# A change to a kernel

A Trainium2 kernel in raw Bass. Each change is traced through the code before it is run; then its result is given, and at the end why.

## The inputs

The reference program's inputs, by name, type and shape:

~~~text
x: float32 [625, 512]
src: int32 [10000]
dst: int32 [10000]
edge_attr_64: float32 [10000, 64]
edge_weight: float32 [10000]
node_vec1: float32 [625, 1]
L0_gnn_W_e: float32 [8, 512, 64]
L0_gnn_W_r: float32 [8, 512, 64]
L0_gnn_a: float32 [8, 320]
L0_ffn_w_gate: float32 [1408, 512]
L0_ffn_w_up: float32 [1408, 512]
L0_ffn_w_down: float32 [512, 1408]
L1_gnn_Wm: float32 [512, 256]
L1_gnn_bm: float32 [256]
L1_gnn_W1: float32 [512, 128]
L1_gnn_b1: float32 [128]
L1_gnn_gamma: float32 [128]
L1_gnn_beta: float32 [128]
L1_gnn_W2: float32 [128, 512]
L1_gnn_b2: float32 [512]
L1_ffn_gate_w: float32 [512, 8]
L1_ffn_W1: float32 [8, 512, 64]
L1_ffn_W2: float32 [8, 64, 512]
L1_ffn_W3: float32 [8, 512, 64]
L2_gnn_Ws: float32 [3, 576, 512]
L2_gnn_bs: float32 [3, 512]
L2_gnn_gammas: float32 [3, 512]
L2_gnn_betas: float32 [3, 512]
L2_ffn_Wg: float32 [512, 8]
L2_ffn_W1: float32 [8, 512, 64]
L2_ffn_b1: float32 [8, 64]
L2_ffn_W2: float32 [8, 64, 512]
L2_ffn_b2: float32 [8, 512]
L3_gnn_f_w1: float32 [64, 16]
L3_gnn_f_b1: float32 [16]
L3_gnn_f_w2: float32 [16, 16]
L3_gnn_f_b2: float32 [16]
L3_gnn_s1_w: float32 [4, 16, 512]
L3_gnn_s1_b: float32 [4, 512]
L3_gnn_b1_w: float32 [4, 16, 512]
L3_gnn_b1_b: float32 [4, 512]
L3_gnn_wq: float32 [4, 512, 512]
L3_gnn_bq: float32 [4, 512]
L3_gnn_wk: float32 [4, 512, 512]
L3_gnn_bk: float32 [4, 512]
L3_gnn_wv: float32 [4, 512, 512]
L3_gnn_bv: float32 [4, 512]
L3_gnn_wo: float32 [4, 512, 512]
L3_gnn_bo: float32 [4, 512]
L3_gnn_s2_w: float32 [4, 16, 512]
L3_gnn_s2_b: float32 [4, 512]
L3_gnn_b2_w: float32 [4, 16, 512]
L3_gnn_b2_b: float32 [4, 512]
L3_gnn_m_w1: float32 [4, 512, 512]
L3_gnn_m_b1: float32 [4, 512]
L3_gnn_m_w2: float32 [4, 512, 512]
L3_gnn_m_b2: float32 [4, 512]
L3_ffn_gate_w: float32 [8, 512]
L3_ffn_biases: float32 [8]
L3_ffn_w1: float32 [8, 512, 1024]
L3_ffn_w3: float32 [8, 512, 1024]
L3_ffn_w2: float32 [8, 1024, 512]
L3_ffn_sw1: float32 [512, 1024]
L3_ffn_sw3: float32 [512, 1024]
L3_ffn_sw2: float32 [1024, 512]
~~~

## The kernel

This version passes the check below. Parts that the changes do not touch are left out, as marked.

~~~python
# ... lines 1 to 4 stand in the diff
F32, F32R, BF16, I16, I32, U32 = (mybir.dt.float32, mybir.dt.float32r, mybir.dt.bfloat16,
                                  mybir.dt.int16, mybir.dt.int32, mybir.dt.uint32)
ALU, ACT, AX = mybir.AluOpType, mybir.ActivationFunctionType, mybir.AxisListType
N, E, D = 625, 10000, 512
P, NT = 125, 5
ET = E // P
GROUPS = ET // 4
CHUNKS = GROUPS // 2
PAIR_ROWS = 128 * 3053
K4 = D // 128
HEADS0, DH0 = 8, 64
HEADS3 = 4
BLOCKS = 4
FREQS = 32
NEG = -1.0e30
BANK = 512
MAIN, TAIL = BANK, N - BANK
MAGIC = 12582912.0
STEPS = 10
MARKS = ET // STEPS
# ... lines 25 to 39 left out
C_END = C_SEL + D
R_BM, R_B1, R_G1, R_BE1, R_B2, R_G2, R_BE2, R_FB1 = 0, 256, 384, 512, 640, 1152, 2688, 4224
# ... lines 42 to 82 stand in the diff
def groups_of(u):
    return ([(j, c, WIDTHS[u]) for j in range(2) for c in range(K4)]
# ... lines 85 to 120 left out
        self.ap, self.filled, self.taken = ap, filled, taken
class Slots:
    def __init__(self, slots, tally):
        self.slots, self.tally, self.turn = slots, tally, {"T": 0, "W": 0, "N": 0}
# ... lines 125 to 131 stand in the diff
        for kind, n in kinds.items():
            for _ in range(n):
# ... lines 134 to 140 stand in the diff
    def passing(name, shape, dt=F32):
        with nc.sbuf_tensor(name, shape, dt) as t:
            return t
    def sem(name):
        return ctx.enter_context(nc.semaphore(name))
# ... lines 146 to 150 left out
    with ctx:
        X = sb("X", [128, NT, D])
        Y = sb("Y", [128, NT, D])
        HRT_LOW = passing("HRT_LOW", [128, 4, N + 1], F32R)
        XT = sb("XT", [128, K4 * N + 4])[:, 0:K4 * N].rearrange("p (c n) -> p c n", c=K4)
        with nc.sbuf_tensor("WR_left", [128, 2 * K4 * D], F32):
            LEFT = passing("LEFT", [128, 2, 2, 4, P], F32R)
        WR = sb("WR", [128, 2, 3, K4 * D])
        XG = passing("XG", [128, SLOTS_X, D])
        CNT_ROWS = sb("CNT", [128, NT, N])
        CNT = CNT_ROWS[0:P, :, :]
        MASK_FLAT = sb("MASK", [P, NT * N + 1], BF16)
        MASK = MASK_FLAT[:, 0:NT * N].rearrange("p (a b) -> p a b", a=NT)
        CWP = MASK_FLAT[:, 0:4 * ET].rearrange("p (e c) -> p e c", c=4)
        G_ROWS = sb("G", [128, NT, N])
        G = G_ROWS[0:P, :, :]
# ... lines 167 to 171 left out
        MODW = sb("MODW", [128, 4, D])
        BR = sb("BR", [128, 3, D])
        CS = sb("CS", [128, C_END])
        PC = sb("PC", [128, 3 * K4 * BLOCKS])
# ... lines 176 to 178 left out
        ONES = sb("ONES", [128, 128])
        HALF = sb("HALF", [P, 1])
        ST = sb("ST", [P, NT, 6])
        MV = sb("MV", [P, NT, 2])
        VE = sb("VE", [P, NT])
        RSTD = sb("RSTD", [P, NT])
        SM = sb("SM", [P, 64])
        DEN = sb("DEN", [P, 2, 4, NT])
# ... lines 187 to 189 left out
        TW = sb("TW", [P, NT, 6])
# ... lines 191 to 199 left out
        NODE = sb("NODE", [P, 2, NT])
# ... lines 201 to 208 left out
        HM = sb("HM", [P, 2, 4, HEADS0])
# ... lines 210 to 212 left out
        UVT = sb("UVT", [128, 3, 4 * HEADS0])
        HT_, XL_, PT_, KT_, V_, PR_ = 0, 2500, 5060, 8185, 10745, 13305
# ... lines 215 to 223 left out
        ctx.enter_context(nc.sbuf_tensor("AR_rest", [128, PR_ + R_END], F32))
        def view(at, parts, *shape, dt=F32):
# ... lines 226 to 237 left out
        HT = view(HT_, 128, K4, N)
# ... lines 239 to 244 stand in the diff
        ROWS = view(PR_, P, R_END)
        HOT = [HOT0, HOT1]
        IDB = [view(12696 + 2000 * b, 128, 2, 1000, dt=I32) for b in range(2)]
# ... lines 248 to 273 left out
        SUMS_IN = [MODW[0:P, 1:4, :].rearrange("p a b -> p (a b)")[:, 0:2 * N].rearrange(
# ... lines 275 to 319 left out
        ID = CS[:, C_ID:C_ID + 128]
        SEL = CS[0:8, C_SEL:C_SEL + D]
        def wm(s, j, n=D):
            return WR[:, s, j, :].rearrange("p (c n) -> p c n", c=K4)[:, :, 0:n]
        PS = ctx.enter_context(nc.psum_tensor("PS", [128, 8 * BANK], F32))
        slots = {}
        for kind, at, size in (("T", 0, BANK), ("W", 2 * BANK, 2 * BANK), ("N", 6 * BANK, BANK)):
# ... lines 327 to 333 left out
        loaded = [sem("weights_in_0"), sem("weights_in_1")]
        rows_in, edge_in = sem("rows_in"), [sem(f"edge_in_{b}") for b in range(4)]
        modw_in, br_in, mod2_in, br2_in, noise_in = map(sem, ("modw_in", "br_in", "mod2_in", "br2_in", "noise_in"))
        weights_used = sem("weights_used")
        vector_step = sem("vector_step")
        start_done = sem("pool_constants")
        var_ready, rstd_ready = sem("var_ready"), sem("rstd_ready")
        y_ready = sem("y_ready")
# ... lines 342 to 345 left out
        diff_filled, diff_taken, score_ready = sem("diff_filled"), sem("diff_taken"), sem("score_ready")
# ... lines 347 to 363 left out
        heads_turned, heads_taken = sem("heads_turned"), sem("heads_taken")
# ... lines 365 to 374 stand in the diff
        spare_in = [sem(f"spare_weights_in_{r}") for r in range(RING)]
# ... lines 376 to 386 left out
        normed_before = []
# ... lines 388 to 393 stand in the diff
            j = of % 3
            eng.wait_ge((gate_filled, up_filled, unit_done)[j], done)
        block = ctx.enter_context(nc.Block())
        def loads(sp):
# ... lines 398 to 402 left out
            batch = [0]
            def load(mats):
                k = batch[0]
                batch[0] += 1
                if k >= 2:
                    sp.wait_ge(weights_used, k - 1)
                for dst, src in mats:
                    sp.dma_start(dst, src).then_inc(loaded[k % 2], 16)
                    landed[k % 2] += 16
            def mat(s, j, name, at=None):
                src = a[name] if at is None else a[name][at]
                return WR[:, s, j, :], src
# ... lines 415 to 488 left out
            load([(WR[:, 0, 0, 0:K4 * 256], a["Wm"]), (WR[:, 0, 1, 0:K4 * 128], a["W1"]),
                  (WR[:, 0, 2, 0:D], a["W2"])])
            load([mat(1, j, x) for j, x in enumerate(("e_W1", "e_W3", "e_W2"))])
            load([mat(0, j, "Wtop", j) for j in range(3)])
# ... lines 493 to 508 stand in the diff
            for q in range(4):
                sp.dma_start(x_slots[512 * q:512 * (q + 1), :].rearrange("(p s) d -> p s d", p=128),
# ... lines 511 to 533 stand in the diff
                elif m == 3:
                    sp.wait_ge(weights_used, k1)
                elif m == 6:
# ... lines 537 to 540 left out
            def shared_weights(u):
                for j, x in enumerate(("x_a", "x_b", "x_c")):
                    m = matrix_of((SHARED_0, SHARED_1)[u], j)
                    landed_in = matrix(m)
                    sp.dma_start(RING_W[m % RING], a[x][2 * EXPERTS + u]).then_inc(landed_in, 16)
            def expert_weights(e, u):
                for j, x in enumerate(("x_a", "x_b", "x_c")):
                    m = matrix_of(unit_of(e, u), j)
                    landed_in = matrix(m)
                    sp.dma_start(RING_W[m % RING], a[x][2 * e + u]).then_inc(landed_in, 16)
            def slot_rows(b):
                lo, hi = SLOT_LOADS[b], SLOT_LOADS[b + 1]
# ... lines 553 to 568 left out
        def _(sp):
# ... lines 570 to 575 left out
        def _(pe):
            n = Tally("pe")
            psum = Slots(slots, n)
            mm = nc.tensor.matmul
            def fill(kind):
                s, _, before = psum.next(kind)
                if before is not None:
                    pe.wait_ge(s.taken, before)
                return s
            def weights(s, mats):
                pe.wait_ge(loaded[s], n.add(loaded[s], 16 * mats))
            def weights_done():
                pe.drain().then_inc(weights_used, 1)
            def wide(s, parts, terms, lhs, rhs):
                for c0, c1 in ((0, MAIN), (MAIN, N)):
                    for k in range(terms):
                        last = mm(s.ap[0:parts, c0:c1], lhs(k), rhs(k)[:, c0:c1],
                                  start=(k == 0), stop=(k == terms - 1))
                last.then_inc(s.filled, 1)
            def narrow(s, cols, pairs):
                for k, (lhs, rhs) in enumerate(pairs):
                    last = mm(s.ap[0:P, 0:cols], lhs, rhs, start=(k == 0), stop=(k == len(pairs) - 1))
# ... lines 598 to 615 stand in the diff
                        pe.wait_ge(s.taken, n.now(s.filled))
            def project_wide(w, m):
                s = fill("W")
                wide(s, 128, K4, lambda k: w[:, k, 128 * m:128 * (m + 1)], lambda k: XT[:, k, :])
                return s, n.now(s.filled)
# ... lines 621 to 628 left out
            def project_narrow(w, t, cols=D, extra=()):
                s = fill("N")
                narrow(s, cols, list(extra) + [(XT[:, k, tile(t)], w[:, k, 0:cols]) for k in range(K4)])
# ... lines 632 to 925 left out
            pe.wait_ge(s.taken, n.now(s.filled))
# ... lines 927 to 930 left out
            def modulation(t):
                s = fill("W")
                for q in range(2):
                    last = mm(s.ap[0:P, D * q:D * (q + 1)], CONDR[:, tile(t)], MODR[:, q, :],
                              start=True, stop=True)
# ... lines 936 to 997 stand in the diff
                return PS[0:rows, BANK * b:BANK * b + cols]
# ... lines 999 to 1089 left out
        def _(act):
# ... lines 1091 to 1093 left out
            def take(kind):
                s, k, _ = psum.next(kind)
                act.wait_ge(s.filled, k)
                return s
            def tile(t):
                return slice(P * t, P * (t + 1))
# ... lines 1100 to 1106 left out
            def transpose_y():
                for t in range(NT):
                    s = take("T")
                    fn(XT[:, :, tile(t)], s.ap[:, 0:4 * P].rearrange("p (c n) -> p c n", c=K4), ACT.Copy)\
                        .then_inc(s.taken, 1)
# ... lines 1112 to 1335 left out
            for t in range(NT):
                s, k, _ = psum.next("N")
# ... lines 1338 to 1352 left out
            fn(ZC, s.ap[0:16, 0:N], ACT.Silu, bias=FW[0:16, 144:145]).then_inc(s.taken, 1)
            s = take("W")
            act.wait_ge(emb_ready, 2)
            fn(COND4[:, :], s.ap[:, 0:N], ACT.Identity, bias=FB2[:, 0:1]).then_inc(s.taken, 1)
            act.wait_ge(s.taken, n.now(s.filled))
            fn(CONDR[:, :], COND4[:, :], ACT.Copy).then_inc(cond_rounded, 1)
            psum.align()
# ... lines 1360 to 1409 stand in the diff
            def bank(b, rows, cols=D):
                return PS[0:rows, BANK * b:BANK * b + cols]
            def turned_copy(n, dst, rows):
                act.wait_ge(turned, n + 1)
                fn(dst[:, :, 0:rows], bank(n % 2, 128, K4 * rows).rearrange("p (c n) -> p c n", c=K4),
                   ACT.Copy).then_inc(turned_taken, 1)
# ... lines 1416 to 1441 left out
        def _(pool):
# ... lines 1443 to 1455 left out
            def inverse_roots(tiles=range(NT)):
                for t in tiles:
                    pool.wait_ge(var_ready, n.add(var_ready))
                    g.tensor_tensor(RSTD[:, t:t + 1], VE[:, t:t + 1], HALF[:, :], ALU.pow)\
                        .then_inc(rstd_ready, 1)
            inverse_roots()
            pool.wait_ge(arow_in, 96)
            pool.wait_ge(loaded[0], 32)
# ... lines 1464 to 1466 left out
            def add_sums(m):
# ... lines 1468 to 1473 left out
                g.indirect_dma_start(
# ... lines 1475 to 1485 stand in the diff
            for m in range(ET + LEAD):
# ... lines 1487 to 1497 left out
            def counted(k):
                pool.wait_ge(slope_ready, k + 1)
                g.tensor_tensor(SP0[k % 4], SP0[k % 4], CNT[:, k // HEADS0, :], ALU.mult).then_inc(counted_ready, 1)
            pool.wait_ge(sums_merged, NT)
            ahead = signed(0)
# ... lines 1503 to 1531 left out
            for l in range(3):
                inverse_roots()
            inverse_roots()
            inverse_roots()
# ... lines 1536 to 1552 stand in the diff
                for r in range(2):
                    g.indirect_dma_start(
                        out=x_slots, out_offset=bass.IndirectOffsetOnAxis(
                            ap=PIDX[:, NT * r + t:NT * r + t + 1], axis=0),
                        in_=Y[0:P, t, :], in_offset=None).then_inc(slots_written, 16)
# ... lines 1558 to 1577 left out
        def _(dve):
# ... lines 1579 to 1581 left out
            def take(kind):
                s, k, _ = psum.next(kind)
                dve.wait_ge(s.filled, k)
                return s
            def step(ins):
                ins.then_inc(vector_step, 1)
                dve.wait_ge(vector_step, n.add(vector_step))
# ... lines 1589 to 1602 stand in the diff
                dve.wait_ge(rstd_ready, n.add(rstd_ready))
                return v.tensor_scalar(dst, src, MV[:, t, 0:1], RSTD[:, t:t + 1], ALU.subtract, ALU.mult)
            def norm_y(t):
                norm(t, Y[0:P, t, :], X[0:P, t, :]).then_inc(y_ready, 1)
                n.add(y_ready)
            def followed(first, second):
                for t in range(NT + 1):
                    if t < NT:
                        first(t)
                    if t:
                        second(t - 1)
            def add_to_stream(t, s, scalar=None, dst=X):
                if scalar is None:
                    v.tensor_tensor(dst[0:P, t, :], s.ap[0:P, :], dst[0:P, t, :], ALU.add)\
                     .then_inc(s.taken, 1)
                else:
                    v.scalar_tensor_tensor(dst[0:P, t, :], s.ap[0:P, :], scalar, dst[0:P, t, :],
                                           ALU.mult, ALU.add).then_inc(s.taken, 1)
                dve.wait_ge(s.taken, n.now(s.filled))
# ... lines 1622 to 1896 left out
            def ffn_unit(chunks=K4, scaled=None, scalar=None, after=None, between=lambda: None):
                for m in range(chunks):
                    s, k, _ = psum.next("W")
# ... lines 1900 to 1902 left out
                    v.tensor_tensor(HT[:, m, :], SG[m % 2], b.ap[:, 0:N], ALU.mult).then_inc(b.taken, 1)
# ... lines 1904 to 1907 left out
                if scaled:
                    dve.wait_ge(b.taken, n.now(b.filled))
                    psum.skip(T=NT)
                    for m in range(chunks):
                        c = take("W")
                        v.tensor_tensor(HT[:, m, :], HT[:, m, :], c.ap[:, 0:N], ALU.mult).then_inc(c.taken, 1)
                def added(t):
                    add_to_stream(t, take("N"), None if scalar is None else scalar(t))
                    if after is not None:
# ... lines 1917 to 1923 stand in the diff
            psum.skip(T=NT)
            step(v.tensor_reduce(TW[:, :, 0], G[:, :, :], AX.X, ALU.add))
# ... lines 1926 to 1938 left out
            def hidden(t):
# ... lines 1940 to 1951 left out
            def added(t):
                s, z = take("N"), ROW[t % 2]
                v.tensor_tensor(z, s.ap[0:P, :], ROWS[:, R_B2:R_B2 + D], ALU.add).then_inc(s.taken, 1)
                dve.wait_ge(relu_ready, n.add(relu_ready))
                step(v.tensor_tensor(X[0:P, t, :], X[0:P, t, :], z, ALU.add))
                stats(t, X[0:P, t, :])
# ... lines 1958 to 1989 left out
            def normed(t):
                norm(t, XL[:, t, :], X[0:P, t, :]).then_inc(layer_ready, 1)
# ... lines 1992 to 1996 left out
            def relu_normed(t, l):
# ... lines 1998 to 2001 left out
                if l < 2:
                    v.tensor_scalar(z, z, 0.0, None, ALU.max).then_inc(layer_ready, 1)
# ... lines 2004 to 2016 stand in the diff
                psum.skip(W=K4)
                followed(summed, lambda t: relu_normed(t, l))
            followed(lambda t: stats(t, X[0:P, t, :]), norm_y)
# ... lines 2020 to 2024 left out
            def hidden_inputs(t):
                s = take("N")
                for i in range(2):
                    last = v.scalar_tensor_tensor(GE[t % 2][i], s.ap[0:P, :], TW[:, t, 1 + i:2 + i],
                                                  ROWS[:, R_FB1:R_FB1 + D], ALU.mult, ALU.add)
                    if i == 0:
                        last.then_inc(negmax_ready, 1)
# ... lines 2032 to 2052 left out
            def joined(t):
                add_to_stream(t, take("N"))
                stats(t, X[0:P, t, :])
# ... lines 2056 to 2067 left out
            def split_weights(j):
                dve.wait_ge(mod_rounded, n.add(mod_rounded))
# ... lines 2070 to 2151 stand in the diff
            step(v.tensor_scalar(BELOW8, BELOW8, 0.0, None, ALU.is_gt))
            v.tensor_scalar(HOME, CS[:, C_I8:C_I8 + 8], float(ROWS_A_SLOT), None, ALU.mult).then_inc(tables_ready, 1)
# ... lines 2154 to 2160 left out
            v.tensor_copy(SM[:, 4:5], SM[:, 3:4]).then_inc(negmax_ready, 1)
# ... lines 2162 to 2246 left out
def mat(w):
    return np.ascontiguousarray(w.reshape(K4, 128, -1).transpose(1, 0, 2)).reshape(128, -1)
# ... lines 2249 to 2265 left out
def laid_out(i):
# ... lines 2267 to 2311 left out
    return {k: np.ascontiguousarray(x) for k, x in a.items()}
def build(nc, arrays):
# ... lines 2314 to 2320 stand in the diff
    arrays = laid_out(inputs)
# ... lines 2322 to 2325 left out
~~~

## The check

Each version is built for the chip and then run in the instruction-level simulator with its race detector on. The run must end, and the outputs must be finite and agree with the reference within bounds. A version can fail by a data race, a semaphore race, a deadlock, NaN or inf, wrong values, a read of memory that it has not written, or a refusal by the build. The simulator fills memory that was never written with NaN and refuses most reads of bytes that still belong to an earlier tile.

## Change 1, to the kernel above

~~~diff
--- before.py
+++ after.py
@@ -1,4 +1,4 @@
-from contextlib import ExitStack, contextmanager
+from contextlib import ExitStack
 import numpy as np
 import concourse.bass as bass
 from concourse import mybir
@@ -42,41 +42,13 @@
 R_END = 4736
 class Tally:
     def __init__(self, engine):
-        self.engine, self.count, self.turn, self.per, self.base = engine, {}, None, {}, {}
+        self.engine, self.count = engine, {}
     def add(self, sem, n=1):
         self.count[sem.name] = self.count.get(sem.name, 0) + n
         return self.now(sem)
     def now(self, sem):
-        c = self.count.get(sem.name, 0)
-        if self.turn is None:
-            return c
-        return self.turn * self.per.get(sem.name, 0) + c
-    @contextmanager
-    def loop(self, turn, trips, loops, name):
-        per = loops[name].get(self.engine, {})
-        self.turn, self.per, before = turn, per, dict(self.count)
-        yield
-        grew = {k: c - before.get(k, 0) for k, c in self.count.items() if c != before.get(k, 0)}
-        for k, c in grew.items():
-            self.count[k] += (trips - 1) * c
-        wrong = grew != {k: v for k, v in per.items() if v}
-        self.turn, self.per = None, {}
-        assert not wrong, (name, self.engine, grew)
+        return self.count.get(sem.name, 0)
 SLOT_LOADS = (0, 2, 6, 11, SLOTS_X)
-LOOPS = {
-    "block": {
-        "pe": {"filled_T0": 5, "y_ready": 10, "filled_T1": 5, "weights_in_0": 48, "filled_N0": 8,
-               "filled_N1": 7, "filled_W0": 33, "filled_W1": 33, "weights_in_1": 48, "mod_split": 2,
-               "prob_ready": 15, "last_prob_ready": 5},
-        "act": {"filled_T0": 5, "filled_T1": 5, "filled_N0": 8, "filled_N1": 7, "negmax_ready": 20,
-               "filled_W0": 33, "filled_W1": 33, "modw_in": 64, "mod2_in": 64, "sums_ready": 3},
-        "dve": {"vector_step": 65, "rstd_ready": 10, "y_ready": 10, "filled_T0": 5, "filled_T1": 5,
-               "filled_N0": 8, "filled_N1": 7, "exp_ready": 20, "filled_W0": 33, "filled_W1": 33,
-               "attn_rows_free": 1, "mlp_rows_free": 1, "mod_rounded": 2, "br_in": 16, "bias_added":
-               10},
-        "pool": {"var_ready": 10, "y_ready": 10, "br_in": 16, "br2_in": 16},
-    },
-}
 TWO_PI = (6.28125, 2029.0 / 2 ** 20, 2.0 * np.pi - 6.28125 - 2029.0 / 2 ** 20)
 WIDTHS = (D, D, 1408 - 2 * D)
 SMALLS = 8
@@ -125,7 +97,7 @@
     def next(self, kind):
         s = self.slots[kind][self.turn[kind] % 2]
         self.turn[kind] += 1
-        first = self.tally.turn is None and self.tally.count.get(s.filled.name, 0) == 0
+        first = self.tally.count.get(s.filled.name, 0) == 0
         before = None if first else self.tally.now(s.filled)
         return s, self.tally.add(s.filled), before
     def skip(self, **kinds):
@@ -134,7 +106,7 @@
                 self.next(kind)
     def align(self):
         self.turn = {"T": 0, "W": 0, "N": 0}
-def program(nc, a, out, loops):
+def program(nc, a, out):
     ctx = ExitStack()
     def sb(name, shape, dt=F32):
         return ctx.enter_context(nc.sbuf_tensor(name, shape, dt))
@@ -239,6 +211,10 @@
         XL = view(XL_, P, NT, D)
         HE = XL
         PT = view(PT_, P, NT, N)
+        PTH = [PT, WR[0:P, 1, 0:2, :].rearrange("p a b -> p (a b)")[:, 0:NT * N].rearrange(
+            "p (c n) -> p c n", c=NT)]
+        SHARE = [Y[:, 2 * b:2 * b + 2, :].rearrange("p a b -> p (a b)")[:, 0:N] for b in range(2)]
+        GAIN, OFFSET = ([view(KT_ + 2 * D * t + D * r, P, D) for t in range(NT)] for r in range(2))
         KT = view(KT_, 128, HEADS3, N)
         V = view(V_, P, NT, D)
         PRB = view(PR_, P, NT, N)
@@ -365,10 +341,10 @@
         negmax_ready, exp_ready, sums_ready = sem("negmax_ready"), sem("exp_ready"), sem("sums_ready")
         weights_summed, prob_ready = sem("weights_summed"), sem("prob_ready")
         relu_ready = sem("relu_ready")
-        last_prob_ready, bias_added = sem("last_prob_ready"), sem("bias_added")
+        bias_added = sem("bias_added")
         absw_ready, kept_ready, quant_ready = sem("absw_ready"), sem("kept_ready"), sem("quant_ready")
         layer_ready = sem("layer_ready")
-        attn_rows_free, mlp_rows_free = sem("attn_rows_free"), sem("mlp_rows_free")
+        value_rows_free = sem("value_rows_free")
         cond_rounded, cond_split = sem("cond_rounded"), sem("cond_split")
         mod_rounded, mod_split = sem("mod_rounded"), sem("mod_split")
         ring_in = [sem(f"expert_weights_in_{r}") for r in range(RING)]
@@ -388,6 +364,8 @@
         landed = [0, 0]
         emb_ready, sin_ready = sem("emb_ready"), sem("sin_ready")
         out_ready, out_done = sem("out_ready"), sem("out_done")
+        def by_tile(slot):
+            return slot.ap[:, 0:NT * 128].rearrange("p (c n) -> p c n", c=NT)[:, :, 0:P]
         def room_for(eng, m):
             of = m - RING
             done = last_unit_of(of) + 1
@@ -493,16 +471,14 @@
             load([(WR[0:64, 1, 0, 0:3 * D], a["Wbot"]), (WR[64:128, 1, 0, 0:3 * D], a["Wbot"]),
                   (WR[0:65, 1, 1, 0:3 * D], a["Wlast"])])
             load([mat(0, 0, "f_W1"), mat(0, 1, "f_W2"), (WR[0:8, 0, 2, 0:D], a["f_b2"])])
-            def attn_rows(i):
+            def mod_rows(i, j, landed_in):
                 for r in range(4):
-                    sp.dma_start(MODW[32 * r:32 * r + 17, 0:2, :], a["modw"][bass.ds(i, 1), :, 0:2, :]
-                                 .rearrange("a p b n -> (a p) b n")).then_inc(modw_in, 16)
+                    sp.dma_start(MODW[32 * r:32 * r + 17, j:j + 2, :], a["modw"][i, :, j:j + 2, :])\
+                      .then_inc(landed_in, 16)
+            def attention_biases(i):
                 sp.dma_start(BR[0:P, 0:2, :], bcast(a["brow"], i * 3 * D, 2 * D, P).rearrange(
                     "p (a b) -> p a b", a=2)).then_inc(br_in, 16)
-            def mlp_rows(i):
-                for r in range(4):
-                    sp.dma_start(MODW[32 * r:32 * r + 17, 2:4, :], a["modw"][bass.ds(i, 1), :, 2:4, :]
-                                 .rearrange("a p b n -> (a p) b n")).then_inc(mod2_in, 16)
+            def mlp_bias(i):
                 sp.dma_start(BR[0:P, 2, :], bcast(a["brow"], i * 3 * D + 2 * D, D, P)).then_inc(br2_in, 16)
             sp.dma_start(EMN, bcast(a["noise"], 0, N, 64)).then_inc(noise_in, 16)
             sp.wait_ge(mod_split, 1)
@@ -511,23 +487,23 @@
                              MODW[:, :, :]).then_inc(slots_zeroed, 16)
             sp.dma_start(x_slots[2048:2048 + 128, :], MODW[:, 0, :]).then_inc(slots_zeroed, 16)
             sp.wait_ge(slots_zeroed, 16 * 5)
-            k0 = batch[0]
-            with sp.Fori(0, BLOCKS) as i:
-                sp.wait_ge(attn_rows_free, i + 1)
-                attn_rows(i)
-                sp.wait_ge(weights_used, i * 2 + k0 - 1)
-                for j in range(3):
-                    sp.dma_start(WR[:, 1, j, :], a["qkv"][bass.ds(i * 3 + j, 1)].rearrange(
-                        "a p n -> (a p) n")).then_inc(loaded[1], 16)
-                sp.wait_ge(mlp_rows_free, i + 1)
-                mlp_rows(i)
-                sp.wait_ge(weights_used, i * 2 + k0)
-                for j in range(3):
-                    sp.dma_start(WR[:, 0, j, :], a["omm"][bass.ds(i * 3 + j, 1)].rearrange(
-                        "a p n -> (a p) n")).then_inc(loaded[0], 16)
-            for s in range(2):
-                landed[s] += 48 * BLOCKS
-            k1 = k0 + 2 * BLOCKS
+            for i in range(BLOCKS):
+                if i:
+                    sp.wait_ge(mod_split, 2 * i)
+                mod_rows(i, 0, modw_in)
+                if i:
+                    sp.wait_ge(mod_split, 2 * i + 1)
+                mod_rows(i, 2, mod2_in)
+                if i:
+                    sp.wait_ge(value_rows_free, i)
+                    sp.wait_ge(bias_added, 2 * NT * (i - 1) + NT)
+                attention_biases(i)
+                load([mat(1, j, "qkv", 3 * i + j) for j in range(3)])
+                if i:
+                    sp.wait_ge(bias_added, 2 * NT * i)
+                mlp_bias(i)
+                load([mat(0, j, "omm", 3 * i + j) for j in range(3)])
+            k1 = batch[0]
             def matrix(m):
                 if m == 0:
                     sp.wait_ge(weights_used, k1 - 1)
@@ -598,18 +574,20 @@
                 last.then_inc(s.filled, 1)
             def tile(t):
                 return slice(P * t, P * (t + 1))
-            def turn_y(ready):
+            def turn_tile(t):
+                s = fill("T")
+                pe.wait_ge(y_ready, n.add(y_ready))
+                for c in range(K4):
+                    last = nc.tensor.transpose(s.ap[:, P * c:P * (c + 1)],
+                                               Y[0:P, t, 128 * c:128 * (c + 1)], ID[0:P, 0:P])
+                last.then_inc(s.filled, 1)
+                return s, n.now(s.filled)
+            def turn_y():
                 for t in range(NT):
-                    s = fill("T")
-                    if ready is not None:
-                        pe.wait_ge(ready, n.add(ready))
-                    for c in range(K4):
-                        last = nc.tensor.transpose(s.ap[:, P * c:P * (c + 1)],
-                                                   Y[0:P, t, 128 * c:128 * (c + 1)], ID[0:P, 0:P])
-                    last.then_inc(s.filled, 1)
+                    turn_tile(t)
                 all_taken("T")
             def transpose_y():
-                turn_y(y_ready)
+                turn_y()
             def all_taken(kinds):
                 for kind in kinds:
                     for s in slots[kind]:
@@ -936,62 +914,130 @@
                 last.then_inc(s.filled, 1)
             n.add(mod_split)
             normed_before.append(n.count[y_ready.name])
-            with pe.Fori(0, BLOCKS) as i, n.loop(i, BLOCKS, loops, "block"):
-                pe.wait_ge(mod_split, n.add(mod_split))
+            def copied(turned_tile):
+                pe.wait_ge(turned_tile[0].taken, turned_tile[1])
+            def part(s, w, m, t0, t1):
+                for k in range(K4):
+                    last = mm(by_tile(s)[:, t0:t1, :], w[:, k, 128 * m:128 * (m + 1)],
+                              XT[:, k, P * t0:P * t1].rearrange("p (c n) -> p c n", n=P),
+                              start=(k == 0), stop=(k == K4 - 1))
+                if t1 == NT:
+                    last.then_inc(s.filled, 1)
+            def project_tiles(w, m):
+                s = fill("W")
+                part(s, w, m, 0, 4)
+                part(s, w, m, 4, NT)
+            def two_projections(turns, wa, ma, wb, mb):
+                copied(turns[1])
+                copied(turns[2])
+                a_ = fill("W")
+                part(a_, wa, ma, 0, 3)
+                turns.append(turn_tile(3))
+                b_ = fill("W")
+                part(b_, wb, mb, 0, 3)
+                turns.append(turn_tile(4))
+                copied(turns[3])
+                part(a_, wa, ma, 3, 4)
+                part(b_, wb, mb, 3, 4)
+                copied(turns[4])
+                part(a_, wa, ma, 4, NT)
+                part(b_, wb, mb, 4, NT)
+            def scores(h):
                 for t in range(NT):
-                    modulation(t)
-                transpose_y()
+                    s = fill("W")
+                    wide(s, P, 1, lambda k: HT[:, h, tile(t)], lambda k: KT[:, h, :])
+            def turn_probs(h, t):
+                probs = G if h % 2 == 0 else PRB
+                s = fill("W")
+                pe.wait_ge(prob_ready, n.add(prob_ready))
+                for c in range(NT):
+                    last = nc.tensor.transpose(by_tile(s)[0:P, c, :], probs[:, t, tile(c)], ID[0:P, 0:P])
+                last.then_inc(s.filled, 1)
+                return s, n.now(s.filled)
+            def shares(h):
+                s = fill("W")
+                pe.wait_ge(sums_ready, n.add(sums_ready))
+                for t in range(NT):
+                    last = nc.tensor.transpose(by_tile(s)[:, t, :],
+                                               DEN[:, h % 2, 3, t:t + 1].broadcast_to([P, 128]), ID[0:P, 0:P])
+                last.then_inc(s.filled, 1)
+            def values(h, moved, between):
+                main, rest = fill("N"), fill("N")
+                for turned_tile in moved:
+                    copied(turned_tile)
+                for k in range(NT):
+                    v_ = V[:, k, 128 * h:128 * (h + 1)]
+                    one = mm(main.ap[:, 0:MAIN], v_, PTH[h % 2][:, k, 0:MAIN], start=(k == 0), stop=(k == NT - 1))
+                    two = mm(rest.ap[:, 0:TAIL], v_, PTH[h % 2][:, k, MAIN:N], start=(k == 0), stop=(k == NT - 1))
+                    if k == NT - 1:
+                        one.then_inc(main.filled, 1)
+                        two.then_inc(rest.filled, 1)
+                    between(k)
+            turns = []
+            pe.wait_ge(mod_split, n.add(mod_split))
+            for t in range(NT):
+                modulation(t)
+            for t in range(3):
+                turns.append(turn_tile(t))
+            for i in range(BLOCKS):
                 weights(1, 3)
-                for h in range(HEADS3):
-                    project_wide(wm(1, 0), h)
-                    project_wide(wm(1, 1), h)
-                all_taken("W")
-                def scores(h, ts):
-                    for t in ts:
-                        s = fill("W")
-                        wide(s, P, 1, lambda k: HT[:, h, tile(t)], lambda k: KT[:, h, :])
-                scores(0, range(NT))
+                two_projections(turns, wm(1, 0), 0, wm(1, 1), 0)
+                for h in range(1, HEADS3):
+                    project_tiles(wm(1, 0), h)
+                    project_tiles(wm(1, 1), h)
+                scores(0)
+                moved = []
                 for t in range(NT):
                     project_narrow(wm(1, 2), t)
+                    if t >= 2:
+                        moved += [turn_probs(0, x) for x in {2: (0, 1), 3: (2, 3), 4: (4,)}[t]]
+                for h in range(HEADS3):
+                    following = []
+                    if h < HEADS3 - 1:
+                        scores(h + 1)
+                    shares(h)
+                    if h == 0:
+                        all_taken("N")
+                    if h == HEADS3 - 1:
+                        pe.wait_ge(mod_split, n.add(mod_split))
+                        modulation(0)
+                    values(h, moved, lambda k: following.append(turn_probs(h + 1, k)) if h < HEADS3 - 1 else None)
+                    moved = following
                 weights_done()
+                modulation(1)
+                modulation(2)
+                weights(0, 3)
                 all_taken("N")
-                for h in range(HEADS3):
-                    probs = G if h % 2 == 0 else PRB
-                    if h + 1 < HEADS3:
-                        scores(h + 1, range(NT))
-                    ready = prob_ready if h < HEADS3 - 1 else last_prob_ready
-                    pe.wait_ge(ready, n.add(ready, NT))
-                    moved = []
-                    for c in range(NT):
-                        s = fill("W")
-                        for t in range(NT):
-                            last = nc.tensor.transpose(s.ap[0:P, 128 * t:128 * t + P],
-                                                       probs[:, t, tile(c)], ID[0:P, 0:P])
-                        last.then_inc(s.filled, 1)
-                        moved.append((s, n.now(s.filled)))
-                    s = fill("W")
-                    def weights_of(k):
-                        pe.wait_ge(moved[k][0].taken, moved[k][1])
-                        return V[:, k, 128 * h:128 * (h + 1)]
-                    wide(s, 128, NT, weights_of, lambda k: PT[:, k, :])
-                all_taken("W")
-                weights(0, 3)
-                pe.wait_ge(mod_split, n.add(mod_split))
-                for t in range(NT + 1):
-                    if t < NT:
-                        project_narrow(wm(0, 0), t)
-                    if t:
-                        modulation(t - 1)
-                transpose_y()
-                for m in range(K4):
-                    project_wide(wm(0, 1), m)
-                all_taken("W")
+                turns = []
+                for t in range(NT):
+                    project_narrow(wm(0, 0), t)
+                    if t < 2:
+                        modulation(3 + t)
+                    else:
+                        turns.append(turn_tile(t - 2))
+                two_projections(turns, wm(0, 1), 0, wm(0, 1), 1)
+                project_tiles(wm(0, 1), 2)
+                project_tiles(wm(0, 1), 3)
+                if i < BLOCKS - 1:
+                    pe.wait_ge(mod_split, n.add(mod_split))
+                ahead = [(), (), (), ()] if i == BLOCKS - 1 else [(0, 1), (2, 3), (4,), ()]
+                hidden = [(s, n.now(s.filled)) for s in slots["W"]]
+                for x in ahead[0]:
+                    modulation(x)
+                for slot_, at in hidden:
+                    pe.wait_ge(slot_.taken, at)
+                turns = []
                 for t in range(NT):
                     s = fill("N")
                     narrow(s, D, [(HT[:, k, tile(t)], wm(0, 2)[:, k, :]) for k in range(K4)])
+                    for x in ahead[min(t + 1, 3)]:
+                        modulation(x)
+                    if t >= 2:
+                        turns.append(turn_tile(t - 2))
                 weights_done()
-                psum.align()
-            transpose_y()
+            turn_tile(3)
+            turn_tile(4)
+            all_taken("T")
             logits([XT], WG[:, 2])
             psum.align()
             def bank(b, rows, cols=D):
@@ -1360,50 +1406,56 @@
             def round_weights(j, rows_in_):
                 act.wait_ge(rows_in_, n.add(rows_in_, 64))
                 fn(MODR[:, :, :], MODW[:, j:j + 2, :], ACT.Copy).then_inc(mod_rounded, 1)
-            with act.Fori(0, BLOCKS) as i, n.loop(i, BLOCKS, loops, "block"):
-                round_weights(0, modw_in)
-                psum.skip(W=NT)
-                transpose_y()
+            def modulations():
+                for t in range(NT):
+                    s = take("W")
+                    fn(GAIN[t], s.ap[0:P, 0:D], ACT.Copy, bias=1.0)
+                    fn(OFFSET[t], s.ap[0:P, D:2 * D], ACT.Copy).then_inc(s.taken, 1)
+            def exp_head(h):
+                probs = G if h % 2 == 0 else PRB
+                for t in range(NT):
+                    s, k, _ = psum.next("W")
+                    act.wait_ge(s.taken, k)
+                    fn(probs[:, t, :], probs[:, t, :], ACT.Exp, bias=DEN[:, h % 2, 0, t:t + 1], scale=-1.0)\
+                        .then_inc(exp_ready, 1)
+            def turned_probs(h):
+                for t in range(NT):
+                    s = take("W")
+                    fn(PTH[h % 2][:, :, tile(t)], by_tile(s)[0:P], ACT.Copy).then_inc(s.taken, 1)
+            round_weights(0, modw_in)
+            modulations()
+            transpose_y()
+            for i in range(BLOCKS):
                 round_weights(2, mod2_in)
                 for h in range(HEADS3):
                     psum.skip(W=1)
                     s = take("W")
-                    fn(KT[:, h, :], s.ap[:, 0:N], ACT.Identity,
-                       bias=PC[:, bass.ds(i * 12 + 4 + h, 1)]).then_inc(s.taken, 1)
+                    fn(KT[:, h, :].rearrange("p (c n) -> p c n", c=NT), by_tile(s), ACT.Identity,
+                       bias=PC[:, i * 12 + 4 + h:i * 12 + 5 + h]).then_inc(s.taken, 1)
                 psum.skip(N=NT)
-                def exp_head(h):
-                    probs = G if h % 2 == 0 else PRB
-                    for t in range(NT):
-                        psum.skip(W=1)
-                        act.wait_ge(negmax_ready, n.add(negmax_ready))
-                        fn(probs[:, t, :], probs[:, t, :], ACT.Exp, bias=DEN[:, h % 2, 1, t:t + 1])\
-                            .then_inc(exp_ready, 1)
                 exp_head(0)
+                turned_probs(0)
                 for h in range(HEADS3):
-                    probs = G if h % 2 == 0 else PRB
                     if h < HEADS3 - 1:
-                        act.wait_ge(sums_ready, n.add(sums_ready))
-                        for t in range(NT):
-                            fn(probs[:, t, :], probs[:, t, :], ACT.Copy, scale=DEN[:, h % 2, 3, t:t + 1])\
-                                .then_inc(prob_ready, 1)
-                    if h + 1 < HEADS3:
                         exp_head(h + 1)
-                    for c in range(NT):
-                        s = take("W")
-                        fn(PT[:, c, :].rearrange("p (c n) -> p c n", c=NT),
-                           s.ap[0:P, 0:640].rearrange("p (c n) -> p c n", c=NT)[:, :, 0:P], ACT.Copy)\
-                            .then_inc(s.taken, 1)
                     s = take("W")
-                    fn(XT[:, h, :], s.ap[:, 0:N], ACT.Copy).then_inc(s.taken, 1)
-                psum.skip(N=NT, W=NT)
+                    fn(SHARE[h % 2].rearrange("p (c n) -> p c n", c=NT), by_tile(s), ACT.Copy).then_inc(s.taken, 1)
+                    psum.skip(N=2)
+                    if h < HEADS3 - 1:
+                        turned_probs(h + 1)
+                psum.skip(N=NT)
+                modulations()
                 transpose_y()
+                if i < BLOCKS - 1:
+                    round_weights(0, modw_in)
                 for m in range(K4):
                     s = take("W")
-                    fn(HT[:, m, :], s.ap[:, 0:N], ACT.Relu,
-                       bias=PC[:, bass.ds(i * 12 + 8 + m, 1)]).then_inc(s.taken, 1)
+                    fn(HT[:, m, :].rearrange("p (c n) -> p c n", c=NT), by_tile(s), ACT.Relu,
+                       bias=PC[:, i * 12 + 8 + m:i * 12 + 9 + m]).then_inc(s.taken, 1)
                 psum.skip(N=NT)
-                psum.align()
-            transpose_y()
+                if i < BLOCKS - 1:
+                    modulations()
+                transpose_y()
             psum.skip(N=1)
             router_exp(TW[:, :, 0:2], scale=-1.0)
             psum.align()
@@ -1475,11 +1527,11 @@
                     out=pair_sums[m % 2], out_offset=bass.IndirectOffsetOnAxis(ap=SIDX[:, m:m + 1], axis=0),
                     in_=CW[:, m, :], in_offset=None, compute_op=ALU.add).then_inc(sums_scattered[m % 2], 16)
             def put_scores(m):
-                pool.wait_ge(score_ready, m + 1)
                 if m:
                     pool.wait_ge(scattered, 16 * m)
                 else:
                     pool.wait_ge(scores_cleared, 16)
+                pool.wait_ge(score_ready, m + 1)
                 g.indirect_dma_start(
                     out=pair_scores, out_offset=bass.IndirectOffsetOnAxis(ap=SIDX[:, m:m + 1], axis=0),
                     in_=TS[:, m % SCORES_AHEAD, :], in_offset=None).then_inc(scattered, 16)
@@ -1536,17 +1588,16 @@
             inverse_roots()
             n.add(y_ready, normed_before[0])
             def add_bias(rows_in_, r):
-                pool.wait_ge(y_ready, n.add(y_ready, NT))
                 pool.wait_ge(rows_in_, n.add(rows_in_, 16))
                 for t in range(NT):
+                    pool.wait_ge(y_ready, n.add(y_ready))
                     g.tensor_tensor(XL[:, t, :], XL[:, t, :], BR[0:P, r, :], ALU.add)\
                      .then_inc(bias_added, 1)
-            with pool.Fori(0, BLOCKS) as i, n.loop(i, BLOCKS, loops, "block"):
+            for i in range(BLOCKS):
                 add_bias(br_in, 1)
                 inverse_roots()
                 add_bias(br2_in, 2)
                 inverse_roots()
-            inverse_roots()
             pool.wait_ge(slots_zeroed, 16 * 5)
             pool.wait_ge(seats_ready, 1)
             for t in range(NT):
@@ -1589,14 +1640,10 @@
             def signal(ins, sem):
                 ins.then_inc(sem, 1)
                 dve.wait_ge(sem, n.add(sem))
-            def carry():
-                if n.turn is not None:
-                    v.tensor_copy(SM[0:1, 5:6], ONES[0:1, 0:1])
             def tile(t):
                 return slice(P * t, P * (t + 1))
             def stats(t, src):
                 step(v.bn_stats(ST[:, t, :], src))
-                carry()
                 step(v.bn_aggr(MV[:, t, :], ST[:, t, :]))
                 v.tensor_scalar(VE[:, t:t + 1], MV[:, t, 1:2], 1e-5, None, ALU.add).then_inc(var_ready, 1)
             def norm(t, dst, src):
@@ -1917,7 +1964,7 @@
                         stats(t, X[0:P, t, :])
                 followed(added, after or (lambda t: None))
             psum.skip(T=NT)
-            v.tensor_scalar(MASK[:, :, :], CNT[:, :, :], 0.5, NEG, ALU.is_lt, ALU.mult)
+            v.tensor_scalar(MASK[:, :, :], CNT[:, :, :], 0.5, -NEG, ALU.is_lt, ALU.mult)
             for u in range(3):
                 ahead = quantized(u + 1) if u < 2 else iter(())
                 ffn_unit(WIDTHS[u] // 128, after=(norm_y if u == 2 else None), between=lambda: next(ahead, None))
@@ -2004,13 +2051,7 @@
                     n.add(layer_ready)
                 else:
                     step(v.tensor_scalar(z, z, 0.0, None, ALU.max))
-                    add = v.tensor_tensor(X[0:P, t, :], X[0:P, t, :], z, ALU.add)
-                    if t == 0:
-                        signal(add, attn_rows_free)
-                    elif t == 1:
-                        signal(add, mlp_rows_free)
-                    else:
-                        step(add)
+                    step(v.tensor_tensor(X[0:P, t, :], X[0:P, t, :], z, ALU.add))
             v.memset(MODW[:, :, :], 0.0).then_inc(mod_split, 1)
             dve.wait_ge(mod_split, 1)
             for l in range(3):
@@ -2070,82 +2111,79 @@
                 v.tensor_tensor(MODR[64:128, :, :], MODW[64:128, j:j + 2, :],
                                 MODR[64:128, :, :].bitcast(F32), ALU.subtract).then_inc(mod_split, 1)
             def modulated_norm(t):
-                if True:
-                    y = Y[0:P, t, :]
-                    step(norm(t, y, XL[:, t, :]))
+                y = Y[0:P, t, :]
+                s, k, _ = psum.next("W")
+                dve.wait_ge(s.taken, k)
+                step(v.scalar_tensor_tensor(y, XL[:, t, :], MV[:, t, 0:1], GAIN[t], ALU.subtract, ALU.mult))
+                dve.wait_ge(rstd_ready, n.add(rstd_ready))
+                v.scalar_tensor_tensor(y, y, RSTD[:, t:t + 1], OFFSET[t], ALU.mult, ALU.add).then_inc(y_ready, 1)
+                n.add(y_ready)
+            def minima(h):
+                probs = G if h % 2 == 0 else PRB
+                for t in range(NT):
                     s = take("W")
-                    step(v.scalar_tensor_tensor(y, s.ap[0:P, 0:D], 1.0, y, ALU.add, ALU.mult))
-                    v.tensor_tensor(y, y, s.ap[0:P, D:2 * D], ALU.add).then_inc(s.taken, 1)
-                    dve.wait_ge(s.taken, n.now(s.filled))
-                    v.tensor_copy(SM[:, 4:5], SM[:, 3:4]).then_inc(y_ready, 1)
-                    n.add(y_ready)
-            with dve.Fori(0, BLOCKS) as i, n.loop(i, BLOCKS, loops, "block"):
-                split_weights(0)
+                    v.tensor_tensor_reduce(out=probs[:, t, :], in0=s.ap[0:P, 0:N], in1=MASK[:, t, :],
+                                           scale=1.0, scalar=3.0e38, op0=ALU.add, op1=ALU.min,
+                                           accum_out=DEN[:, h % 2, 0, t:t + 1]).then_inc(s.taken, 1)
+            def counted(h):
+                probs = G if h % 2 == 0 else PRB
                 for t in range(NT):
-                    modulated_norm(t)
+                    dve.wait_ge(exp_ready, n.add(exp_ready))
+                    v.tensor_tensor_reduce(
+                        out=probs[:, t, :], in0=probs[:, t, :], in1=CNT[:, t, :], scale=1.0,
+                        scalar=1e-30, op0=ALU.mult, op1=ALU.add, accum_out=DEN[:, h % 2, 2, t:t + 1])\
+                     .then_inc(prob_ready, 1)
+                dve.wait_ge(prob_ready, n.add(prob_ready, NT))
+                v.reciprocal(DEN[:, h % 2, 3, :], DEN[:, h % 2, 2, :]).then_inc(sums_ready, 1)
+                psum.skip(W=NT)
+            def attention_of(h):
+                for lo, hi in ((0, MAIN), (MAIN, N)):
+                    s = take("N")
+                    v.tensor_tensor(XT[:, h, lo:hi], s.ap[:, 0:hi - lo], SHARE[h % 2][:, lo:hi], ALU.mult)\
+                     .then_inc(s.taken, 1)
+            def added(t):
+                dve.wait_ge(bias_added, n.add(bias_added))
+                add_to_stream(t, take("N"), dst=XL)
+                stats(t, XL[:, t, :])
+            def joined(t):
+                dve.wait_ge(bias_added, n.add(bias_added))
+                add_to_stream(t, take("N"), dst=XL)
+                step(v.tensor_tensor(X[0:P, t, :], X[0:P, t, :], XL[:, t, :], ALU.add))
+                stats(t, X[0:P, t, :])
+            split_weights(0)
+            for t in range(NT):
+                modulated_norm(t)
+            for i in range(BLOCKS):
                 psum.skip(T=NT)
-                split_weights(2)
                 for h in range(HEADS3):
                     s = take("W")
-                    v.tensor_scalar(HT[:, h, :], s.ap[:, 0:N], PC[:, bass.ds(i * 12 + h, 1)],
-                                    128.0 ** -0.5, ALU.add, ALU.mult).then_inc(s.taken, 1)
+                    v.tensor_scalar(HT[:, h, :].rearrange("p (c n) -> p c n", c=NT), by_tile(s),
+                                    PC[:, i * 12 + h:i * 12 + h + 1], -128.0 ** -0.5, ALU.add, ALU.mult)\
+                     .then_inc(s.taken, 1)
                     psum.skip(W=1)
+                    if h == 1:
+                        split_weights(2)
+                minima(0)
+                counted(0)
                 dve.wait_ge(br_in, n.add(br_in, 16))
-                def maxima(h):
-                    probs = G if h % 2 == 0 else PRB
-                    for t in range(NT):
-                        s = take("W")
-                        carry()
-                        v.tensor_tensor_reduce(out=probs[:, t, :], in0=s.ap[0:P, 0:N], in1=MASK[:, t, :],
-                                               scale=1.0, scalar=-3.0e38, op0=ALU.add, op1=ALU.max,
-                                               accum_out=DEN[:, h % 2, 0, t:t + 1]).then_inc(s.taken, 1)
-                        dve.wait_ge(s.taken, n.now(s.filled))
-                        v.tensor_scalar(DEN[:, h % 2, 1, t:t + 1], DEN[:, h % 2, 0, t:t + 1], -1.0, None,
-                                        ALU.mult).then_inc(negmax_ready, 1)
-                maxima(0)
+                for t in range(NT):
+                    s = take("N")
+                    last = v.tensor_tensor(V[:, t, :], s.ap[0:P, :], BR[0:P, 0, :], ALU.add)
+                    last.then_inc(s.taken, 1)
+                v.tensor_copy(SM[:, 4:5], SM[:, 3:4]).then_inc(value_rows_free, 1)
                 for h in range(HEADS3):
-                    probs = G if h % 2 == 0 else PRB
-                    for t in range(NT):
-                        if h == 0:
-                            s = take("N")
-                            v.tensor_tensor(V[:, t, :], s.ap[0:P, :], BR[0:P, 0, :], ALU.add)\
-                             .then_inc(s.taken, 1)
-                        dve.wait_ge(exp_ready, n.add(exp_ready))
-                        step(v.tensor_tensor_reduce(
-                            out=probs[:, t, :], in0=probs[:, t, :], in1=CNT[:, t, :], scale=1.0,
-                            scalar=0.0, op0=ALU.mult, op1=ALU.add, accum_out=DEN[:, h % 2, 2, t:t + 1]))
-                    step(v.tensor_scalar(DEN[:, h % 2, 3, :], DEN[:, h % 2, 2, :], 1e-30, None, ALU.max))
                     if h < HEADS3 - 1:
-                        v.reciprocal(DEN[:, h % 2, 3, :], DEN[:, h % 2, 3, :]).then_inc(sums_ready, 1)
-                    else:
-                        step(v.reciprocal(DEN[:, h % 2, 3, :], DEN[:, h % 2, 3, :]))
-                        for t in range(NT):
-                            v.tensor_scalar(probs[:, t, :], probs[:, t, :], DEN[:, h % 2, 3, t:t + 1],
-                                            None, ALU.mult).then_inc(last_prob_ready, 1)
-                    if h + 1 < HEADS3:
-                        maxima(h + 1)
-                    psum.skip(W=NT + 1)
-                def attention_added(t):
-                    dve.wait_ge(bias_added, n.add(bias_added))
-                    add_to_stream(t, take("N"), dst=XL)
-                    if t == NT - 1:
-                        signal(v.tensor_copy(SM[:, 4:5], SM[:, 3:4]), attn_rows_free)
-                    stats(t, XL[:, t, :])
-                followed(attention_added, modulated_norm)
+                        minima(h + 1)
+                    psum.skip(W=1)
+                    if h < HEADS3 - 1:
+                        counted(h + 1)
+                    attention_of(h)
+                followed(added, modulated_norm)
                 psum.skip(T=NT)
+                if i < BLOCKS - 1:
+                    split_weights(0)
                 psum.skip(W=K4)
-                for t in range(NT):
-                    dve.wait_ge(bias_added, n.add(bias_added))
-                    add_to_stream(t, take("N"), dst=XL)
-                    if t == NT - 1:
-                        signal(v.tensor_copy(SM[:, 4:5], SM[:, 3:4]), mlp_rows_free)
-                    stats(t, XL[:, t, :])
-                psum.align()
-            dve.wait_ge(rstd_ready, n.add(rstd_ready, NT))
-            def joined(t):
-                step(v.tensor_tensor(X[0:P, t, :], X[0:P, t, :], XL[:, t, :], ALU.add))
-                stats(t, X[0:P, t, :])
-            followed(joined, norm_y)
+                followed(added if i < BLOCKS - 1 else joined, modulated_norm if i < BLOCKS - 1 else norm_y)
             v.tensor_copy(SM[:, 4:5], SM[:, 3:4]).then_inc(arena_free, 1)
             dve.wait_ge(tables_ready, 4)
             step(v.tensor_scalar(ABOVE, ABOVE, 0.0, None, ALU.is_gt))
@@ -2314,7 +2352,7 @@
     aps = {k: nc.dram_tensor(f"in_{k}", x.shape, mybir.dt.from_np(x.dtype), kind="ExternalInput").ap()
            for k, x in arrays.items()}
     out = nc.dram_tensor("out_0", (N, D), F32, kind="ExternalOutput").ap()
-    program(nc, aps, out, LOOPS)
+    program(nc, aps, out)
 def kernel(**inputs):
     import concourse.bacc as _bacc
     from concourse.bass_utils import run_bass_kernel_spmd as _run
~~~

### Trace

1. Hunks in order.
 - `Tally` loses its loop arithmetic and `LOOPS` goes.
 - `PTH` adds a second transposed-probability buffer in `WR[0:P, 1, 0:2]`. `SHARE` lies in `Y` tiles 0-1 and 2-3. `GAIN`/`OFFSET` lie from `KT_`.
 - Semaphores: `value_rows_free` replaces `attn_rows_free` and `mlp_rows_free`, and `last_prob_ready` goes.
 - SP unrolls its block loads, with waits on `mod_split`, `value_rows_free` and `bias_added`.
 - PE splits projections by tile, issues `modulation` early, and adds `shares` and a `values` that fills two N slots.
 - ACT gains `modulations`, `turned_probs` and the `SHARE` copy.
 - Pool reorders two waits in `put_scores` and waits `y_ready` per tile.
 - DVE negates the scores, uses `minima`/`counted`, multiplies by `SHARE` in `attention_of`, and merges `joined` into the last block.

2. Sign of the scores. HT is scaled by `-128.0 ** -0.5`, MASK holds +1e30 where the count is below 0.5, and `minima` takes the min. `ACT.Exp` with `scale=-1.0` and bias `DEN[.., 0]` gives exp(min - x), which is at most 1 and 0 where masked. The sum starts at 1e-30, so the reciprocal is finite. The values hold.

3. SP waits. The memset brings `mod_split` to 1, block 0 to 2 and then 3. For i = 1, `mod_rows(1, 0)` waits for 2 and `mod_rows(1, 2)` for 3; each is the split that last read those rows. For i = 3 the values are 6 and 7, again the splits of block 2. BR rows 0-1 wait `value_rows_free` i and `bias_added` 10(i-1)+5; row 2 waits 10i. Pool emits 5 and 5 per block, so both match. For i = 0 the old free-row waits vanish; BR's earlier users, if any, are in omitted lines.

4. Weights. The f_ batch went into set 0, so `k0` is odd and qkv goes to set 1 through `load`. PTH[1] overwrites the q and k matrices: 3125 of 4096 floats. Its first writer is `turned_probs(1)`, fed by transposes that PE issues after all projections. The reload waits `weights_used`, raised by the drain after `values(3)`. Closed by `weights_done()`.

5. Slot counts per block. W on PE: 8 projections, 20 scores, 20 probability transposes, 4 shares, 10 modulations, 4 hidden = 66. ACT and DVE walk the same sequence. N: 5 + 8 + 5 + 5 = 23 on all three. Over four blocks both totals are even, so losing the loop's `align` leaves DVE's W and N turns unchanged.

6. GAIN/OFFSET over KT and V. The region is 8185 to 13305, exactly KT plus V. `modulation(0)` is issued before `values(3)`, yet tile 0 covers only 8185 to 9209, which is KT, last read by `scores(3)` earlier on PE. Tile 2's OFFSET is the first to reach V at 10745, and `modulation(2)` follows `values(3)`. The Trainium skill's TensorE page states that matmuls complete in program order, so the `filled` wait protects both.

7. Bank use in `part`. Tiles 0-3 occupy columns 0-508 of the first bank and tile 4 begins at 512, the next bank. The later `start=True` for tile 3 clears bits of the bank, while tiles 0-2 are already complete; the skill's PSUM page says that only bits are cleared, not data. No sum is lost.

8. Scores and probabilities. `minima(h + 1)` writes the buffer of head h-1. It needs `scores(h + 1)` filled, issued on PE after `turn_probs(h - 1, ...)`. ACT's exp waits `s.taken`, `counted` waits `exp_ready`, and the transpose waits `prob_ready`. The chain is complete.

9. SHARE, first head. ACT writes `SHARE[h % 2]` with `.then_inc(s.taken, 1)` on a W slot. DVE reads it in `attention_of(h)`, whose only wait is `take("N")`, that is, N `filled` from PE; `psum.skip(W=1)` merely calls `next`. Does PE carry ACT's write to DVE? For h = 0 let shares use slot x. `turn_probs(1, 0)` takes the other slot and `turn_probs(1, 1)` takes x, so `fill("W")` waits for shares' `taken`. That happens in `between(1)`, before the k = 4 matmuls that raise N `filled`. Ordered for h = 0, and identically for h = 1 and 2.

10. SHARE, h = 3. The callback returns None when `h < HEADS3 - 1` is false, so no transposes enter `values(3)`. W order is `turn_probs(3, 0..4)` on a, b, a, b, a; `shares(3)` on b; `modulation(0)` on a. The fill for `modulation(0)` waits `turn_probs(3, 4)`, not shares. `copied(turned_tile)` waits those same five transposes, and ACT copies them (`turned_probs(h + 1)` at the end of h = 2) before it takes shares(3).

11. Is there another route? Slot b is next filled by `modulation(1)`, after `values(3)` and `weights_done()`. The `mod_split` wait concerns DVE's split made during the projections. The `fill("N")` waits concern `attention_of(2)`. DVE itself has no W wait between `counted(3)` and `attention_of(3)`; its first W `taken` wait is in `modulated_norm`, later. Thus ACT's write of `SHARE[1]` (Y tiles 2-3) and DVE's read for head 3 have no ordering semaphore. Ten matmuls usually give ACT time, so the values may be right, but the accesses are unordered in every block.

12. Remaining SHARE hazards. Reuse at h + 2 is safe: `values(h + 1)` filled both N slots after DVE's takes of head h. DVE's rewriting of Y in `modulated_norm` comes later on the same engine, after further waits.

13. Progress. PE's `turn_tile(t - 2)` at t = 2 needs y of tile 0, which `followed` produces after `added(1)`. Pool's `inverse_roots` counts 5 and 5 per block, and the extra call left with the separate `joined` pass. No cycle appears.

14. Forecast: the unordered ACT write and DVE read of `SHARE[1]` for head 3 exists on every schedule and should be reported by the race detector in block 0. The other checks close, apart from overlays in omitted lines.

Verdict before the run: it fails with a data race (chance of passing: 8 in 100).

### Result

The version failed with a data race.

~~~text
RaceCondition: Single-core race (core 0)
READ(Y) without proper synchronization with prior op WRITE(Y) which is Activation instruction #820, but this READ is only synchronized with Activation instructions through #819.
Prior Instruction I-9712 : ACT Activation wait:S[filled_W0]>=64 out=[dt.float32@Y_set+1024:[[2560, 128], [1, 625]]] in=[dt.float32@PS_set+1024:[[4096, 128], [128, 5], [1, 125]], 0, 1, 0] func=ActivationFunctionType.Copy  update:S[taken_W0]++1
Current Instruction I-14906 : DVE TensorTensor wait:S[filled_N1]>=47 out=[dt.float32@XT_set+1875:[[2504, 128], [1, 512]]] in=[dt.float32@PS_set+3584:[[4096, 128], [1, 512]], dt.float32@Y_set+1024:[[2560, 128], [1, 512]]] op=AluOpType.mult  update:S[taken_N1]++1
~~~

## Trying a fix

Step 11 found it. ACT #820 writes Y at 1024, `SHARE[1]`, updating `taken_W0`; DVE reads it behind only `filled_N1`, while `psum.skip(W=1)` waits for nothing. The repair can make DVE wait for that slot's `taken`.

~~~diff
--- before.py
+++ after.py
@@ -2175,7 +2175,8 @@
                     if h < HEADS3 - 1:
                         minima(h + 1)
-                    psum.skip(W=1)
+                    s, k, _ = psum.next("W")
                     if h < HEADS3 - 1:
                         counted(h + 1)
+                    dve.wait_ge(s.taken, k)
                     attention_of(h)
                 followed(added, modulated_norm)
~~~

`psum.next` advances the same turn and count as the skip did, and the wait covers ACT's `SHARE` copy before either DVE read, for every head. ACT needs nothing later from DVE to make that copy, so no cycle appears. Any later increment of the slot follows a PE fill that waits for this one, so the semaphore stays ordered. The remaining risk is a second fault hidden behind this race, perhaps in omitted overlays. Chance of passing: 84 in 100.

The patched version passed the check.

The patched version passed, which bears out that the missing wait was the fault; it was not run on a chip. The patch cures it: the awaited count rises on ACT's copy itself. For heads 0 to 2 the order was already there, so the wait is needed only for head 3. No part of the change is given up. PE could instead wait for that `taken` before the last value matmuls of head 3.

## Why change 1 failed

The rule is in the Trainium skill's architecture page: engines run in parallel, and only a semaphore orders them. On a chip DVE could multiply by stale bytes of Y; not run. The earlier kernel had no SHARE: it scaled the probabilities before transposing them, under `prob_ready` or `last_prob_ready`.

The trace in hindsight. The forecast was right, by the real cause. Steps 9 to 11 decided it.

Step 6 is false in "exactly KT plus V": 8185 to 13305 is 5120 floats, while KT is 2500 and V 2560, 5060 together, with 60 between them. Its boundaries for tiles 0 and 2 recount right.

The pass of the patched version settles, for the simulator, the doubts over slot counts, the new buffers, the SP waits and progress. Step 3 left BR's earlier users to omitted lines.

To carry over. When one engine starts reading a buffer that another engine fills, look for a semaphore, or a chain of them, from that write to that read in every trip. Where the order comes only indirectly, through a third engine's slot reuse, check the last trip, whose interleaved work may be absent.
